# A change to a kernel

A Trainium2 kernel in raw Bass. Each change is traced through the code before it is run; then its result is given, and at the end why.

## The inputs

From the reference program:

~~~python
kernel_name = 'mk_gnn_resnorm_d1_gnn_r8_8547be'
_drawn_inputs = setup_inputs
def setup_inputs(seed: int=0):
    np.random.seed(seed)
    _w = jnp.asarray
    def _rec_inputs():
        import jax
        import jax.numpy as jnp
        _gk = jax.random.key(seed)
        x = -0.0001006 + 1 * jax.random.normal(jax.random.fold_in(_gk, 1), (12500, 96), jnp.float32)
        _s = jax.random.randint(jax.random.fold_in(_gk, 2), (200000,), 0, 12500, jnp.int32)
        _d = jax.random.randint(jax.random.fold_in(_gk, 3), (200000,), 0, 12500, jnp.int32)
        _loop = jnp.arange(12500, dtype=jnp.int32)
        src = jnp.concatenate([_s, _d, _loop])
        dst = jnp.concatenate([_d, _s, _loop])
        _o = jnp.argsort(dst, stable=True)
        src = src[_o]
        dst = dst[_o]
        edge_attr_96 = 5.93493e-05 + 1.00006 * jax.random.normal(jax.random.fold_in(_gk, 11), (412500, 96), jnp.float32)
        return (x, src, dst, edge_attr_96)
    x, src, dst, edge_attr_96 = _rec_inputs()
    def _L0_gnn_setup():
        import jax, jax.numpy as jnp
        import numpy as np
        N_NODES = 6250
        N_EDGES = 100000
        IN_DIM = 96
        NUM_HEADS = 8
        HEAD_DIM = IN_DIM // NUM_HEADS
        key = jax.random.key(seed)
        ks = jax.random.split(key, 11)
        s = 1.0 / np.sqrt(IN_DIM)
        return {'x': jax.random.normal(ks[0], (N_NODES, IN_DIM), dtype=jnp.float32), 'edge_index': jax.random.randint(ks[1], (2, N_EDGES), 0, N_NODES, dtype=jnp.int64), 'edge_attr': jax.random.normal(ks[2], (N_EDGES, IN_DIM), dtype=jnp.float32), 'Wq': jax.random.normal(ks[3], (IN_DIM, IN_DIM), dtype=jnp.float32) * s, 'bq': jax.random.normal(ks[4], (IN_DIM,), dtype=jnp.float32) * s, 'Wk': jax.random.normal(ks[5], (IN_DIM, IN_DIM), dtype=jnp.float32) * s, 'bk': jax.random.normal(ks[6], (IN_DIM,), dtype=jnp.float32) * s, 'We': jax.random.normal(ks[7], (IN_DIM, IN_DIM), dtype=jnp.float32) * s, 'be': jax.random.normal(ks[8], (IN_DIM,), dtype=jnp.float32) * s, 'Wv': jax.random.normal(ks[9], (IN_DIM, IN_DIM), dtype=jnp.float32) * s, 'bv': jax.random.normal(ks[10], (IN_DIM,), dtype=jnp.float32) * s}
    _L0_gnn_all = _L0_gnn_setup()
    _L0_gnn_in = {k: v for k, v in _L0_gnn_all.items() if k in ('Wq', 'bq', 'Wk', 'bk', 'We', 'be', 'Wv', 'bv')}
    del _L0_gnn_all
    return {'x': x, 'src': src, 'dst': dst, 'edge_attr_96': edge_attr_96, 'L0_gnn_Wq': _L0_gnn_in['Wq'], 'L0_gnn_bq': _L0_gnn_in['bq'], 'L0_gnn_Wk': _L0_gnn_in['Wk'], 'L0_gnn_bk': _L0_gnn_in['bk'], 'L0_gnn_We': _L0_gnn_in['We'], 'L0_gnn_be': _L0_gnn_in['be'], 'L0_gnn_Wv': _L0_gnn_in['Wv'], 'L0_gnn_bv': _L0_gnn_in['bv']}
def setup_inputs(seed=0):
    import zlib
    import numpy as np
    out = dict(_drawn_inputs(seed))
    spreads = {}
    factors = {}
    for name, (base, spread) in spreads.items():
        noise = np.random.default_rng([zlib.crc32(name.encode()), seed]).standard_normal(out[name].shape)
        drawn = base * np.exp(spread * noise) if base else spread * noise
        out[name] = jnp.asarray(drawn.astype(out[name].dtype))
    for name, factor in factors.items():
        out[name] = (out[name] * factor).astype(out[name].dtype)
    return out
~~~

## The kernel

This version passes the check below. Parts that the changes do not touch are left out, as marked.

~~~python
from contextlib import ExitStack
import concourse.bass as bass
from concourse import mybir
ALU = mybir.AluOpType
ACT = mybir.ActivationFunctionType
AX_X = mybir.AxisListType.X
F32 = mybir.dt.float32
BF16 = mybir.dt.bfloat16
I32 = mybir.dt.int32
I16 = mybir.dt.int16
P = 128
HEADS = 8
G = 8
GB = 4
CHUNK = P * G
WIN = 42
PER_WIN, PER_WIN_SHIFT = 1561, 16
PARTS = 3
SUM_LAG = 2
SEL = WIN * PARTS
SEL_READ = 127
RING = 4
HALF = RING // 2
ROUND = 8
IDX_RING = 16
IDX_GROUP = 4
IDX_AHEAD = 8
NP = 125
NP16 = 112
NQ16 = 96
BATCH = 4
NOWHERE = -1.0e6
def at_least(engine, sem, value):
    if not (isinstance(value, int) and value <= 0):
        engine.wait_ge(sem, value)
def run_steps(engine, step, chunks, lag, round_values=None, from_round=0, unroll=ROUND, ahead=0):
    rounds = (chunks - 1 - ahead) // unroll
    if from_round == 0:
        for s in range(unroll):
            step(s, s, None)
    with engine.Fori(1, rounds) as i:
        values = [None] * unroll if round_values is None else round_values(i)
        for u in range(unroll):
            step(i * unroll + u, u, values[u])
    for s in range(rounds * unroll, chunks + lag):
        step(s, s % unroll, None)
def run_batches(engine, step, batches, lag, shift=0, after_first=None, before_last=None):
# ... lines 48 to 59 left out
def gnn_kernel(nc, x, src, dst, edge_attr, Wq, bq, Wk, bk, We, be, Wv, bv, out):
    N, D = x.shape
    E = src.shape[0]
    HD = D // HEADS
    DA = D + 1
    DZ = D + HEADS
    C = (E + CHUNK - 1) // CHUNK
    DUP = C * CHUNK - E
    NQ = 100
    NJ = C // NQ
    FULL = NQ * NJ
    REST = C - FULL
    TURNS = NJ * G // GB
    TILES = N // NP
    N_PAD = N + 2 * WIN
    QSCALE = float(HD) ** -0.5
    EPS_LN = 1e-5
    assert 2 <= REST and E // CHUNK == C - 1 and NP * TILES == N and DUP % G == GB
    BATCHES = TILES // BATCH
    assert TILES % BATCH == 0 and BATCHES % 4 == 1
    assert all(d // WIN <= d * PER_WIN >> PER_WIN_SHIFT <= d // WIN + 1 for d in range(N))
# ... lines 81 to 83 left out
    kv_dram = nc.dram_tensor("kv_table", (N, 2 * D), F32)
    q_dram = nc.dram_tensor("q_table", (N_PAD * PARTS, D), BF16)
    dst16_dram = nc.dram_tensor("dst_by_chunk", (C * CHUNK,), I16)
    base_dram = nc.dram_tensor("chunk_base", (C,), I32)
    extra_dram = nc.dram_tensor("chunk_extra_windows", (C,), I32)
    with ExitStack() as ctx:
        def sb(name, shape, dt=F32):
            return ctx.enter_context(nc.sbuf_tensor(name, shape, dt))
        def sem(name):
            return ctx.enter_context(nc.semaphore(name))
        iota_i = sb("iota_i", [P, P], I32)
        part_i = sb("part_i", [P, 1], I32)
        iota = sb("iota", [P, P])
# ... lines 97 to 100 left out
        w_kvq = sb("w_kvq", [DA, 3 * D])
        w_e = sb("w_e", [DA, D])
        kv_mem = sb("kv", [P, RING * G * 2 * D])
        kv = kv_mem[:, :].rearrange("p (u g d) -> p u g d", g=G, d=2 * D)
        kv_out = kv_mem[:, 0:4 * BATCH * 2 * D].rearrange("p (u j d) -> p u j d", j=BATCH, d=2 * D)
        msg_mem = sb("msg", [P, 2 * G * DZ])
        msg = msg_mem[:, :].rearrange("p (u g f) -> p u g f", g=G, f=DZ)
        x_in = msg_mem[:, 0:4 * BATCH * D].rearrange("p (u j d) -> p u j d", j=BATCH, d=D)
        q_rest = sb("q_rest", [P, 2, BATCH, D])
        q_out = sb("q_out", [P, 4, BATCH, PARTS, D], BF16)
        pad_rows = sb("pad_rows", [N_PAD - N, PARTS * D], BF16)
        accT = sb("accT", [P, N_PAD])
        xT = accT[0:DA, 0:N]
# ... lines 114 to 124 left out
        extra_tab = sb("extra_tab", [1, C], I32)
        most = sb("most", [1, 1], I32)
        base_all = sb("base_all", [P, C], I32)
        minus_id = sb("minus_id", [SEL, C])
        rel = sb("rel", [P, C * G])
        ea = sb("ea", [P, RING, G, D])
        dst_b = sb("dst_b", [SEL, RING, CHUNK], I16)
        q_win = sb("q_win", [SEL_READ, RING, D], BF16)
        src_idx = sb("src_idx", [P, IDX_RING, G], I32)
        eaT = sb("eaT", [DA, CHUNK])
        away = sb("away", [SEL, CHUNK], BF16)
        ohT = sb("ohT", [SEL, 2, CHUNK], BF16)
        oh = sb("oh", [P, 2, G, WIN])
        kqe = sb("kqe", [P, G, D])
        raw_score = sb("raw_score", [P, G * HEADS])
        score = sb("score", [P, 2, G * HEADS])
        f_node_id = sb("f_node_id", [SEL, 1])
        f_ohT = sb("f_ohT", [SEL, CHUNK], BF16)
        f_rel = sb("f_rel", [P, G])
# ... lines 144 to 153 left out
        eaT_ps, e_ps, q_ps = [ctx.enter_context(nc.psum_tensor(name, [P, 1024], F32)) for name in ("eaT_ps", "e_ps", "q_ps")]
        sum_ps = [ctx.enter_context(nc.psum_tensor(f"sum_ps{i}", [P, 512], F32)) for i in range(2)]
        bank = [two[:, k * 512:(k + 1) * 512] for two in (eaT_ps, e_ps, q_ps) for k in range(2)] + [one[:, :] for one in sum_ps]
        def by_edge(ps):
            return ps[:, :].rearrange("p (b x) -> p b x", b=2)[:, :, 0:GB * D].rearrange("p b (g d) -> p b g d", d=D)
        def edge_rows(ps, g):
            return ps[:, g // GB * 512 + g % GB * D:g // GB * 512 + (g % GB + 1) * D]
        def in_banks(rows):
            return rows.rearrange("p (b g) d -> p b g d", b=2)
# ... lines 163 to 192 left out
        node_id_ready = sem("node_id_ready")
        dst_turned = sem("dst_turned")
        rel_made = sem("rel_made")
        most_ready = sem("most_ready")
# ... lines 197 to 208 left out
        ohT_built = sem("ohT_built")
        kq_done = sem("kq_done")
        kqe_done = sem("kqe_done")
        heads_summed = sem("heads_summed")
        score_ready = sem("score_ready")
        exp_done = sem("exp_done")
        msg_ready = sem("msg_ready")
        acc_added = sem("acc_added")
        f_ea_in = sem("f_ea_in")
        f_src_in = sem("f_src_in")
        f_dst_in = sem("f_dst_in")
        f_q_win_in = sem("f_q_win_in")
        f_kv_in = sem("f_kv_in")
# ... lines 222 to 229 left out
        f_kqe_done = sem("f_kqe_done")
        f_heads_summed = sem("f_heads_summed")
        f_score_ready = sem("f_score_ready")
        f_exp_done = sem("f_exp_done")
        f_msg_ready = sem("f_msg_ready")
        f_rel_set = sem("f_rel_set")
        f_oh_built = sem("f_oh_built")
        f_sums_ready = sem("f_sums_ready")
        f_acc_added = sem("f_acc_added")
        f_chunk_done = sem("f_chunk_done")
        f_chunk_done_act = sem("f_chunk_done_act")
        acc_turned = sem("acc_turned")
        x_res_in = [sem(f"x_res_in{i}") for i in range(4)]
# ... lines 243 to 257 left out
        NODE_PARTS = [(0, NP16), (NP16, NP)]
# ... lines 259 to 263 left out
        def landed(engine, sems, c, u, per_load):
            if isinstance(c, int):
                engine.wait_ge(sems[u], per_load * (c // RING + 1))
            else:
                engine.wait_ge(sems[u], (c - u) * (per_load // RING) + per_load)
        IN_TAB = "these tables hold a chunk's least destination and how many further windows it has"
        def load_bases(engine, first, count):
            return nc.values_load_multi_w_load_instructions(
                base_tab[0:1, bass.ds(first, count)], engines=(engine.engine,), min_val=0, max_val=N - 1,
                skip_runtime_bounds_check_because=IN_TAB)[1]
        def taken(engine, sem, value=1):
            engine.wait_ge(sem, value)
            engine.sem_clear(sem)
        f_looked = sem("f_looked")
        def further_pass(engine, chunk, every=None):
            reach = engine.value_load(most[0:1, 0:1], min_val=0, max_val=N // WIN + 1)
            with engine.If(reach > 0):
                with engine.Fori(0, C) as c:
                    if every is not None:
                        every(c)
                    extra = engine.value_load(extra_tab[0:1, bass.ds(c, 1)], min_val=0, max_val=N // WIN + 1)
                    with engine.If(extra > 0):
                        chunk(c, extra)
                    engine.sem_inc(f_looked, 1)
        def wait_all(engine, sems):
            for u in range(4):
                engine.wait_ge(sems[u], 32 * ((BATCHES - u + 3) // 4))
        def wait_batch(engine, sems, b, u):
            engine.wait_ge(sems[u], 32 * (b // 4 + 1) if isinstance(b, int) else (b - u) * 8 + 32)
        def within(node):
            return nc.s_assert_within(node, 0, N_PAD - WIN, skip_runtime_bounds_check_because=
                                      "a chunk's windows end with the one that holds its greatest destination or the next")
        def load_sources(engine, s, u):
            count = max(0, min(IDX_GROUP, C - s)) if isinstance(s, int) else IDX_GROUP
            whole = count - 1 if isinstance(s, int) and s + count == C else count
            if whole > 0:
                engine.dma_start(src_idx[:, u:u + whole, :], src[bass.ds(s * CHUNK, whole * CHUNK)].rearrange(
                    "(c p g) -> p c g", p=P, g=G)).then_inc(src_idx_in[u // IDX_GROUP], 16)
            if whole < count:
                engine.dma_start(src_idx[:, u + whole, :], src[E - CHUNK:E].rearrange(
                    "(p g) -> p g", g=G)).then_inc(src_idx_in[u // IDX_GROUP], 16)
        def load_x(engine, b, h):
            for lo, hi in NODE_PARTS:
                engine.dma_start(x_in[lo:hi, h, :, :], x_t[lo:hi, bass.ds(b * BATCH, BATCH), :]).then_inc(x_in_landed[h], 16)
        block = ctx.enter_context(nc.Block())
        @block.sync
        def _(sp):
            def node_batch(b, u):
                sp.wait_ge(kv_evac, (b + 1) * 2)
                for lo, hi in NODE_PARTS:
                    sp.dma_start(kv_t[lo:hi, bass.ds(b * BATCH, BATCH), :], kv_out[lo:hi, u, :, :]).then_inc(kv_stored[u], 16)
            for b in range(4):
                load_x(sp, b, b)
# ... lines 317 to 330 left out
            def load_queries(u, base):
                sp.dma_start(q_win[:, u, :], q_dram[bass.ds(base * PARTS, SEL_READ), :]).then_inc(q_win_in[u], 16)
            def load_destinations(s, h):
                count = min(HALF, C - s) if isinstance(s, int) else HALF
                sp.dma_start(dst_b[:, h * HALF:h * HALF + count, :], dst16_dram[bass.ds(s * CHUNK, count * CHUNK)].rearrange(
                    "(a c r) -> a c r", a=1, c=count).to_broadcast((SEL, count, CHUNK))).then_inc(dst_b_in[h], 16)
# ... lines 337 to 368 left out
            def first_edge_of(c):
                return nc.s_assert_within(c * CHUNK - (c // (C - 1)) * DUP, 0, E - CHUNK,
                                          skip_runtime_bounds_check_because="c is below C")
# ... lines 372 to 375 left out
            def further(c, extra):
                base = sp.value_load(base_tab[0:1, bass.ds(c, 1)], min_val=0, max_val=N - 1)
                first_edge = first_edge_of(c)
                sp.dma_start(ea[:, 0, :, :], edge_attr[bass.ds(first_edge, CHUNK), :].rearrange(
                    "(p g) d -> p g d", g=G)).then_inc(f_ea_in, 16)
                sp.dma_start(dst_b[:, 0, :], dst16_dram[bass.ds(c * CHUNK, CHUNK)].rearrange(
                    "(a r) -> a r", a=1).to_broadcast((SEL, CHUNK))).then_inc(f_dst_in, 16)
                sp.dma_start(q_win[0:SEL, 0, :], q_dram[bass.ds(base * PARTS, SEL), :]).then_inc(f_q_win_in, 16)
                with sp.Fori(0, extra) as j:
                    taken(sp, f_load_go)
                    row = within(base + (j + 1) * WIN)
                    sp.dma_start(q_win[0:SEL, 0, :], q_dram[bass.ds(row * PARTS, SEL), :]).then_inc(f_q_win_in, 16)
                taken(sp, f_chunk_done)
            def load_res(b, u):
                for lo, hi in NODE_PARTS:
                    sp.dma_start(x_res[lo:hi, u, :, :], x_t[lo:hi, bass.ds(b * BATCH, BATCH), :]).then_inc(x_res_in[u], 16)
# ... lines 392 to 396 left out
            def output(b, u):
                if not isinstance(b, int) or 1 <= b and b + 3 < BATCHES:
                    sp.wait_ge(res_added, b)
                    load_res(b + 3, (u + 3) % 4)
                if not isinstance(b, int) or b >= 2:
                    v = (u - 2) % 4
                    sp.wait_ge(y_ready, b - 1)
                    for lo, hi in NODE_PARTS:
                        sp.dma_start(out_t[lo:hi, bass.ds((b - 2) * BATCH, BATCH), :], y[lo:hi, v, :, :]).then_inc(y_stored[v], 16)
# ... lines 406 to 446 left out
            def step(s, u, _):
                slot = u % RING
                at_least(pool, msg_ready, s - RING + 1)
                if u % IDX_GROUP == 0:
                    if isinstance(s, int):
                        pool.wait_ge(src_idx_in[u // IDX_GROUP], 16 * (s // IDX_RING + 1 + (s + IDX_GROUP >= C)))
                    else:
                        pool.wait_ge(src_idx_in[u // IDX_GROUP], (s - u) * (16 // IDX_RING) + 16)
                pool.sem_inc(slots_taken, 1)
                for g in range(G):
                    pool.indirect_dma_start(kv[:, slot, g, :], None, kv_dram[:, :],
                                            bass.IndirectOffsetOnAxis(ap=src_idx[:, u, g:g + 1], axis=0)
                                            ).then_inc(kv_in[slot], 16)
# ... lines 460 to 466 left out
            def further(c, extra):
                pool.sem_inc(f_looked, 1)
# ... lines 469 to 476 left out
        def _(pe):
# ... lines 478 to 502 left out
            def turn_destinations():
                pe.wait_ge(dst_float, 1)
                for t in range(TURNS):
# ... lines 506 to 508 left out
                    for g in range(GB):
                        last = nc.tensor.transpose(bank[6 + t % 2][:, g * NQ:(g + 1) * NQ], rows[:, first + g, :], ident[0:NQ, 0:NQ])
                    last.then_inc(dst_turned, 1)
            for b in range(BATCHES + 1):
                node_batch(b, b % 4)
                if b == 8:
                    turn_destinations()
            def query_batch(b, u):
                at_least(pe, q_first_off, b - 3)
                for j in range(BATCH):
                    last = nc.tensor.matmul(bank[2 + u][0:NP, j * D:(j + 1) * D], xT[:, (b * BATCH + j) * NP:(b * BATCH + j + 1) * NP],
                                            w_kvq[:, 2 * D:3 * D], start=True, stop=True)
                last.then_inc(q_done, 1)
            pe.wait_ge(w_q_scaled, 1)
            pe.wait_ge(kv_evac, 2 * BATCHES)
            for b in range(BATCHES):
                query_batch(b, b % 4)
            pe.wait_ge(q_first_off, BATCHES)
            pe.wait_ge(rel_made, TURNS + 1)
            pe.wait_ge(w_e_in, 32)
            pe.wait_ge(ones_ready, 3)
            def step(s, u, _):
                u = u % RING
                n, w = s - SUM_LAG, (u - SUM_LAG) % 2
                whole = not isinstance(s, int) or s < C
                summing = not isinstance(s, int) or 0 <= n < C
                if whole:
                    if u % HALF == 0:
                        if isinstance(s, int):
                            pe.wait_ge(ea_in[u // HALF], 16 * (s // RING + 1))
                        else:
                            pe.wait_ge(ea_in[u // HALF], (s - u) * (16 // RING) + 16)
                    for g in range(G):
                        last = nc.tensor.transpose(eaT_ps[0:D, g * P:(g + 1) * P], ea[:, u, g, :], ident[:, :])
                    last.then_inc(pe_turned, 1)
                if summing:
                    pe.wait_ge(msg_ready, n + 1)
                    at_least(pe, acc_added, n - 1)
                    for g in range(G):
                        last = nc.tensor.matmul(sum_ps[w][0:DZ, 0:WIN], msg[:, w, g, :], oh[:, w, g, :],
                                                start=(g == 0), stop=(g == G - 1))
                if whole:
                    pe.wait_ge(ohT_built, s + 1)
                    at_least(pe, kqe_done, s)
                    landed(pe, q_win_in, s, u, 16)
                    sel = ohT[:, u % 2, :].rearrange("n (p g) -> n g p", g=G)
                    for g in range(G):
                        nc.tensor.matmul(edge_rows(q_ps, g), sel[:, g, :], q_win[0:SEL, u, :],
                                         start=(g % GB == 0), stop=(g % GB == GB - 1), skip_group_check=True)
                    pe.wait_ge(eaT_copied, s + 1)
                    for g in range(G):
                        last = nc.tensor.matmul(edge_rows(e_ps, g), eaT[:, g * P:(g + 1) * P], w_e[:, :],
                                                start=True, stop=True)
                last.then_inc(pe_projected, 1)
            run_steps(pe, step, C, SUM_LAG)
            def further(c, extra):
                sel = f_ohT[:, :].rearrange("n (p g) -> n g p", g=G)
                def add_queries(first):
# ... lines 567 to 607 left out
        def _(act):
# ... lines 609 to 638 left out
            def query_batch(b, u):
                if not isinstance(b, int) or b < BATCHES:
                    act.wait_ge(q_done, b + 1)
                    if not isinstance(b, int) or b >= 4:
                        wait_batch(act, q_stored, b - 4, u)
                    nc.scalar.copy(q_out[0:NP, u, :, 0, :], bank[2 + u][0:NP, 0:BATCH * D].rearrange(
                        "p (j d) -> p j d", d=D)).then_inc(q_first, 1)
                if not isinstance(b, int) or b >= 1:
                    act.wait_ge(q_first_off, b)
                    nc.scalar.copy(q_out[0:NP, (u - 1) % 4, :, 1, :], q_rest[0:NP, (u - 1) % 2, :, :]).then_inc(q_second, 1)
            run_batches(act, query_batch, BATCHES, 1, 1)
            act.wait_ge(node_id_ready, 1)
            def measure(s, u):
                if u % HALF == 0:
                    landed_half(act, s, u)
                at_least(act, ohT_built, s)
                nc.scalar.activation(away[:, :], dst_b[:, u, :], ACT.Abs, bias=minus_id[:, bass.ds(s, 1)]).then_inc(away_done, 1)
            def select(s, u):
                act.wait_ge(away_done, s + 1)
                nc.scalar.activation(ohT[:, u % 2, :], away[:, :], ACT.Relu, bias=1.0, scale=-1.0).then_inc(ohT_built, 1)
            def step(s, u, _):
                c, v = s - 1, (u - 1) % 2
                coming = not isinstance(s, int) or s + 1 < C
                if not isinstance(s, int) or s < C:
                    act.wait_ge(pe_turned, s + 1)
                    nc.scalar.copy(eaT[0:D, :], eaT_ps[0:D, :]).then_inc(eaT_copied, 1)
                if coming:
                    measure(s + 1, (u + 1) % RING)
                if not isinstance(s, int) or 0 <= c < C:
                    act.wait_ge(score_ready, c + 1)
                    nc.scalar.activation(msg[:, v, :, D:DZ],
                                         score[:, v, :].rearrange("p (g h) -> p g h", g=G), ACT.Exp).then_inc(exp_done, 1)
                if coming:
                    select(s + 1, (u + 1) % RING)
                if u % IDX_GROUP == 0:
                    load_sources(act, s + IDX_AHEAD, (u + IDX_AHEAD) % IDX_RING)
            measure(0, 0)
            select(0, 0)
            run_steps(act, step, C, 1, unroll=IDX_RING, ahead=IDX_AHEAD)
            def further(c, extra):
                taken(act, f_turned)
                nc.scalar.copy(eaT[0:D, :], eaT_ps[0:D, :]).then_inc(f_eaT_copied, 1)
                taken(act, f_score_ready)
                nc.scalar.activation(msg[:, 0, :, D:DZ], score[:, 0, :].rearrange("p (g h) -> p g h", g=G),
                                     ACT.Exp).then_inc(f_exp_done, 1)
                taken(act, f_chunk_done_act)
            act.wait_ge(most_ready, 1)
            further_pass(act, further)
            act.wait_ge(eps_set, 1)
            def output(b, u):
                if not isinstance(b, int) or 1 <= b <= BATCHES:
                    h = (u - 1) % 2
                    act.wait_ge(var_ready, b)
                    nc.scalar.activation(std[0:NP, h, :], mean_var[0:NP, h, :, 1], ACT.Sqrt, bias=eps[0:NP, 0:1]).then_inc(rooted, 1)
                if not isinstance(b, int) or b >= 2:
                    v = (u - 2) % 4
                    act.wait_ge(coef_ready, b - 1)
                    for j in range(BATCH):
                        last = nc.scalar.activation(y[0:NP, v, j, :], y[0:NP, v, j, :], ACT.Identity,
                                                    scale=std_inv[0:NP, v % 2, j:j + 1], bias=shift[0:NP, v % 2, j:j + 1])
                    last.then_inc(y_ready, 1)
            run_batches(act, output, BATCHES, 2)
        @block.vector
        def _(dve):
            nc.vector.memset(eps[:, :], EPS_LN).then_inc(eps_set, 1)
            dve.wait_ge(iota_made, 3)
            nc.vector.tensor_copy(iota[:, :], iota_i[:, :]).then_inc(ident_step, 1)
            nc.vector.tensor_copy(part[:, :], part_i[:, :]).then_inc(ident_step, 1)
            nc.vector.tensor_scalar(sel_row_i[:, :], sel_row_i[:, :], 9, None, ALU.logical_shift_right).then_inc(ident_step, 1)
            dve.wait_ge(ident_step, 3)
            nc.vector.tensor_copy(sel_row[:, :], sel_row_i[:, :]).then_inc(ident_step, 1)
            nc.vector.tensor_tensor(ident[:, :], iota[:, :], part[:, 0:1].to_broadcast((P, P)), ALU.is_equal).then_inc(ident_ready, 1)
            dve.wait_ge(w_kvq_in, 16 * 6)
            nc.vector.tensor_scalar(w_kvq[:, 2 * D:3 * D], w_kvq[:, 2 * D:3 * D], QSCALE, None, ALU.mult).then_inc(w_q_scaled, 1)
            rows = dst_nat.rearrange("q (j r) -> q j r", j=NJ)
            dve.wait_ge(dst_float, 1)
            nc.vector.tensor_reduce(lohi[0:NQ, 0, :], rows, AX_X, ALU.min).then_inc(range_step, 1)
            nc.vector.tensor_reduce(lohi[0:NQ, 1, :], rows, AX_X, ALU.max).then_inc(range_step, 1)
            dve.wait_ge(ends_in, 64)
            nc.vector.tensor_reduce(lohi_end[:, 0:1], dst_end_row[:, :], AX_X, ALU.min).then_inc(range_step, 1)
            nc.vector.tensor_reduce(lohi_end[:, 1:2], dst_end_row[:, :], AX_X, ALU.max).then_inc(range_step, 1)
            dve.wait_ge(range_step, 4)
            nc.vector.tensor_copy(lohi_i[0:NQ, 0, :], lohi[0:NQ, 0, :]).then_inc(range_step, 1)
# ... lines 722 to 724 left out
            dve.wait_ge(range_step, 8)
            nc.vector.tensor_scalar(lohi_i[0:NQ, 2, :], lohi_i[0:NQ, 2, :], PER_WIN, None, ALU.mult).then_inc(range_step, 1)
            nc.vector.tensor_scalar(lohi_end_i[:, 2:3], lohi_end_i[:, 2:3], PER_WIN, None, ALU.mult).then_inc(range_step, 1)
            dve.wait_ge(range_step, 10)
            nc.vector.tensor_scalar(lohi_i[0:NQ, 3, :], lohi_i[0:NQ, 2, :], PER_WIN_SHIFT, None, ALU.logical_shift_right).then_inc(range_step, 1)
            dve.wait_ge(range_step, 11)
            nc.vector.tensor_scalar(lohi_end_i[:, 3:4], lohi_end_i[:, 2:3], PER_WIN_SHIFT, None,
                                    ALU.logical_shift_right).then_inc(range_ready, 1)
            rel_v = rel[:, 0:FULL * G].rearrange("p (q j g) -> p q j g", j=NJ, g=G)
            for t in range(TURNS):
                j, first = t * GB // G, t * GB % G
                dve.wait_ge(dst_turned, t + 1)
                ps = bank[6 + t % 2][:, 0:GB * NQ].rearrange("p (g q) -> p q g", g=GB)
                nc.vector.tensor_copy(rel_v[:, :, j, first:first + GB], ps).then_inc(rel_made, 1)
            nc.vector.tensor_copy(rel[:, FULL * G:C * G], dst_end[:, :, :].rearrange("p c g -> p (c g)")).then_inc(rel_made, 1)
            dve.wait_ge(tabs_in, 48)
            nc.vector.tensor_reduce(most[:, :], extra_tab[:, :], AX_X, ALU.max).then_inc(most_ready, 1)
            dve.wait_ge(most_ready, 1)
            dve.wait_ge(rel_made, TURNS + 1)
            nc.vector.tensor_scalar(minus_id[:, :], base_all[0:SEL, :], sel_row[0:SEL, 0:1], -1.0,
                                    ALU.add, ALU.mult).then_inc(node_id_ready, 1)
            rel_cg = rel[:, :].rearrange("p (c g) -> p c g", g=G)
            nc.vector.tensor_tensor(rel_cg, rel_cg, base_all[:, :].unsqueeze(2).to_broadcast((P, C, G)),
                                    ALU.subtract).then_inc(node_id_ready, 1)
            dve.wait_ge(node_id_ready, 2)
            tail = (C - 1) * G
            nc.vector.memset(rel[0:DUP // G + 1, tail:tail + GB], NOWHERE).then_inc(node_id_ready, 1)
            nc.vector.memset(rel[0:DUP // G, tail + GB:tail + G], NOWHERE).then_inc(node_id_ready, 1)
            dve.wait_ge(node_id_ready, 4)
            def query_batch(b, u):
                if not isinstance(b, int) or b < BATCHES:
                    dve.wait_ge(q_first, b + 1)
                    at_least(dve, q_parts_ready, b - 1)
                    nc.vector.tensor_tensor(q_rest[0:NP, u % 2, :, :], bank[2 + u][0:NP, 0:BATCH * D].rearrange("p (j d) -> p j d", d=D),
                                            q_out[0:NP, u, :, 0, :], ALU.subtract).then_inc(q_first_off, 1)
                    nc.vector.memset(accT[:, b * BATCH * NP:(b + 1) * BATCH * NP], 0.0).then_inc(acc_zeroed, 1)
                if not isinstance(b, int) or b >= 1:
                    dve.wait_ge(q_second, b)
                    nc.vector.tensor_tensor(q_out[0:NP, (u - 1) % 4, :, 2, :], q_rest[0:NP, (u - 1) % 2, :, :],
                                            q_out[0:NP, (u - 1) % 4, :, 1, :], ALU.subtract).then_inc(q_parts_ready, 1)
            for b in range(BATCHES + 1):
                query_batch(b, b % 4)
            dve.wait_ge(acc_zeroed, 1 + BATCHES)
            def step(s, u, base):
                u = u % RING
                n, h = s - SUM_LAG, u % 2
                scoring = not isinstance(s, int) or s < C
                dve.wait_ge(pe_projected, s + 1)
                if scoring:
                    landed(dve, kv_in, s, u, 16 * G)
                    nc.vector.tensor_tensor(in_banks(kqe[:, :, :]), in_banks(kv[:, u, :, 0:D]), by_edge(q_ps), ALU.mult).then_inc(kq_done, 1)
                    nc.vector.tensor_tensor(oh[:, h, :, :], iota[:, 0:WIN].unsqueeze(1).to_broadcast((P, G, WIN)),
                                            rel[:, bass.ds(s * G, G)].unsqueeze(2).to_broadcast((P, G, WIN)), ALU.is_equal)
                    dve.wait_ge(kq_done, s + 1)
                    nc.vector.tensor_tensor(in_banks(kqe[:, :, :]), in_banks(kqe[:, :, :]), by_edge(e_ps), ALU.mult).then_inc(kqe_done, 1)
                if not isinstance(s, int) or 0 <= n < C:
                    if base is None:
                        base = dve.value_load(base_tab[0:1, bass.ds(n, 1)], min_val=0, max_val=N - 1)
                    at_least(dve, acc_added, n)
                    acc = accT[0:DZ, bass.ds(base, WIN)]
                    nc.vector.tensor_tensor(acc, sum_ps[h][0:DZ, 0:WIN], acc, ALU.add).then_inc(acc_added, 1)
                if scoring:
                    dve.wait_ge(kqe_done, s + 1)
                    nc.vector.tensor_reduce(raw_score[:, :], kqe[:, :, :].rearrange("p g (h d) -> p (g h) d", d=HD),
                                            AX_X, ALU.add).then_inc(heads_summed, 1)
                    dve.wait_ge(heads_summed, s + 1)
                    nc.vector.tensor_scalar(score[:, h, :], raw_score[:, :], -5.0, 5.0, ALU.max, ALU.min).then_inc(score_ready, 1)
                    dve.wait_ge(exp_done, s + 1)
                    nc.vector.tensor_tensor(msg[:, h, :, 0:D].rearrange("p g (h d) -> p g h d", d=HD),
                                            kv[:, u, :, D:2 * D].rearrange("p g (h d) -> p g h d", d=HD),
                                            msg[:, h, :, D:DZ].unsqueeze(3).to_broadcast((P, G, HEADS, HD)),
                                            ALU.mult).then_inc(msg_ready, 1)
            run_steps(dve, step, C, SUM_LAG, lambda i: load_bases(dve, i * ROUND - SUM_LAG, ROUND))
            def further(c, extra):
                base = dve.value_load(base_tab[0:1, bass.ds(c, 1)], min_val=0, max_val=N - 1)
                def find_queries():
                    taken(dve, f_id_set)
                    nc.vector.tensor_tensor(f_ohT[:, :], dst_b[:, 0, :], f_node_id[:, 0:1].to_broadcast((SEL, CHUNK)),
                                            ALU.is_equal).then_inc(f_ohT_built, 1)
                    taken(dve, f_q_added)
                nc.vector.tensor_scalar(f_node_id[:, :], minus_id[:, bass.ds(c, 1)], -1.0, None, ALU.mult).then_inc(f_id_set, 1)
                taken(dve, f_dst_in, 16)
                find_queries()
                with dve.Fori(0, extra) as j:
                    dve.sem_inc(f_load_go, 1)
                    nc.vector.tensor_scalar(f_node_id[:, :], f_node_id[:, :], float(WIN), None, ALU.add).then_inc(f_id_set, 1)
                    find_queries()
                dve.wait_ge(f_kv_in, (c + 1) * (16 * G))
                nc.vector.tensor_tensor(in_banks(kqe[:, :, :]), in_banks(kv[:, 0, :, 0:D]), by_edge(q_ps), ALU.mult).then_inc(f_kq_done, 1)
                taken(dve, f_kq_done)
                taken(dve, f_e_ready)
                nc.vector.tensor_tensor(in_banks(kqe[:, :, :]), in_banks(kqe[:, :, :]), by_edge(e_ps), ALU.mult).then_inc(f_kqe_done, 1)
                taken(dve, f_kqe_done)
                nc.vector.tensor_reduce(raw_score[:, :], kqe[:, :, :].rearrange("p g (h d) -> p (g h) d", d=HD),
                                        AX_X, ALU.add).then_inc(f_heads_summed, 1)
                taken(dve, f_heads_summed)
                nc.vector.tensor_scalar(score[:, 0, :], raw_score[:, :], -5.0, 5.0, ALU.max, ALU.min).then_inc(f_score_ready, 1)
                taken(dve, f_exp_done)
                nc.vector.tensor_tensor(msg[:, 0, :, 0:D].rearrange("p g (h d) -> p g h d", d=HD),
                                        kv[:, 0, :, D:2 * D].rearrange("p g (h d) -> p g h d", d=HD),
                                        msg[:, 0, :, D:DZ].unsqueeze(3).to_broadcast((P, G, HEADS, HD)),
                                        ALU.mult).then_inc(f_msg_ready, 1)
                nc.vector.tensor_copy(f_rel[:, :], rel[:, bass.ds(c * G, G)]).then_inc(f_rel_set, 1)
                taken(dve, f_rel_set)
                with dve.Fori(0, extra) as j:
                    nc.vector.tensor_scalar(f_rel[:, :], f_rel[:, :], float(-WIN), None, ALU.add).then_inc(f_rel_set, 1)
                    taken(dve, f_rel_set)
                    nc.vector.tensor_tensor(f_oh[:, :, :], iota[:, 0:WIN].unsqueeze(1).to_broadcast((P, G, WIN)),
                                            f_rel[:, :].unsqueeze(2).to_broadcast((P, G, WIN)),
                                            ALU.is_equal).then_inc(f_oh_built, 1)
                    taken(dve, f_sums_ready)
                    acc = accT[0:DZ, bass.ds(within(base + (j + 1) * WIN), WIN)]
                    nc.vector.tensor_tensor(acc, sum_ps[0][0:DZ, 0:WIN], acc, ALU.add).then_inc(f_acc_added, 1)
            further_pass(dve, further)
            def output(b, u):
                h, v, w = u % 2, (u - 1) % 4, (u - 2) % 2
                first = not isinstance(b, int) or b < BATCHES
                second = not isinstance(b, int) or 1 <= b <= BATCHES
# ... lines 843 to 845 left out
                if first:
                    dve.wait_ge(acc_turned, b + 1)
                    nc.vector.tensor_scalar(zi, sums[:, :, D:DZ], 1e-6, None, ALU.add).then_inc(z_step, 1)
                if first:
                    dve.wait_ge(z_step, 2 * b + 1)
# ... lines 851 to 878 left out
_INS = ['x', 'src', 'dst', 'edge_attr_96', 'L0_gnn_Wq', 'L0_gnn_bq', 'L0_gnn_Wk', 'L0_gnn_bk',
        'L0_gnn_We', 'L0_gnn_be', 'L0_gnn_Wv', 'L0_gnn_bv']
def kernel(**inputs):
# ... lines 882 to 887 left out
    for name in _INS:
        a = _np.ascontiguousarray(inputs[name])
        arrays[f"in_{name}_dram"] = a
        args.append(nc.dram_tensor(f"in_{name}_dram", a.shape, _mybir.dt.from_np(a.dtype), kind="ExternalInput").ap())
    args.append(nc.dram_tensor("out_0_dram", inputs["x"].shape, _mybir.dt.float32, kind="ExternalOutput").ap())
# ... lines 893 to 896 left out
~~~

## The check

Each version is built for the chip and then run in the instruction-level simulator with its race detector on. The run must end, and the outputs must be finite and agree with the reference within bounds. A version can fail by a data race, a semaphore race, a deadlock, NaN or inf, wrong values, a read of memory that it has not written, or a refusal by the build. The simulator fills memory that was never written with NaN and refuses most reads of bytes that still belong to an earlier tile.

## Change 1, to the kernel above

~~~diff
--- before.py
+++ after.py
@@ -16,7 +16,7 @@
 WIN = 42
 PER_WIN, PER_WIN_SHIFT = 1561, 16
 PARTS = 3
-SUM_LAG = 2
+SUM_LAG = 3
 SEL = WIN * PARTS
 SEL_READ = 127
 RING = 4
@@ -71,7 +71,7 @@
     REST = C - FULL
     TURNS = NJ * G // GB
     TILES = N // NP
-    N_PAD = N + 2 * WIN
+    N_PAD = N + 3 * WIN
     QSCALE = float(HD) ** -0.5
     EPS_LN = 1e-5
     assert 2 <= REST and E // CHUNK == C - 1 and NP * TILES == N and DUP % G == GB
@@ -104,7 +104,7 @@
         kv = kv_mem[:, :].rearrange("p (u g d) -> p u g d", g=G, d=2 * D)
         kv_out = kv_mem[:, 0:4 * BATCH * 2 * D].rearrange("p (u j d) -> p u j d", j=BATCH, d=2 * D)
         msg_mem = sb("msg", [P, 2 * G * DZ])
-        msg = msg_mem[:, :].rearrange("p (u g f) -> p u g f", g=G, f=DZ)
+        msg = msg_mem[:, :].rearrange("p (k g f) -> p k g f", g=G, f=DZ)
         x_in = msg_mem[:, 0:4 * BATCH * D].rearrange("p (u j d) -> p u j d", j=BATCH, d=D)
         q_rest = sb("q_rest", [P, 2, BATCH, D])
         q_out = sb("q_out", [P, 4, BATCH, PARTS, D], BF16)
@@ -134,7 +134,14 @@
         eaT = sb("eaT", [DA, CHUNK])
         away = sb("away", [SEL, CHUNK], BF16)
         ohT = sb("ohT", [SEL, 2, CHUNK], BF16)
-        oh = sb("oh", [P, 2, G, WIN])
+        end_rel = sb("end_rel", [P, C, 2])
+        end_mask = sb("end_mask", [P, C, 2, G], BF16)
+        ones = sb("ones", [P, 1])
+        beyond = sb("beyond", [1, C])
+        oh = sb("oh", [P, 2, 2, WIN])
+        weight = sb("weight", [P, 2, G * HEADS])
+        end_msg = sb("end_msg", [P, 2, 2, DZ])
+        f_covered = sb("f_covered", [P, G])
         kqe = sb("kqe", [P, G, D])
         raw_score = sb("raw_score", [P, G * HEADS])
         score = sb("score", [P, 2, G * HEADS])
@@ -212,6 +219,11 @@
         heads_summed = sem("heads_summed")
         score_ready = sem("score_ready")
         exp_done = sem("exp_done")
+        weights_split = sem("weights_split")
+        end_msg_ready = sem("end_msg_ready")
+        ends_step = sem("ends_step")
+        inner_counted = sem("inner_counted")
+        reach_step = sem("reach_step")
         msg_ready = sem("msg_ready")
         acc_added = sem("acc_added")
         f_ea_in = sem("f_ea_in")
@@ -233,6 +245,7 @@
         f_exp_done = sem("f_exp_done")
         f_msg_ready = sem("f_msg_ready")
         f_rel_set = sem("f_rel_set")
+        f_covered_set = sem("f_covered_set")
         f_oh_built = sem("f_oh_built")
         f_sums_ready = sem("f_sums_ready")
         f_acc_added = sem("f_acc_added")
@@ -276,12 +289,12 @@
             engine.sem_clear(sem)
         f_looked = sem("f_looked")
         def further_pass(engine, chunk, every=None):
-            reach = engine.value_load(most[0:1, 0:1], min_val=0, max_val=N // WIN + 1)
+            reach = engine.value_load(most[0:1, 0:1], min_val=0, max_val=N // WIN + 2)
             with engine.If(reach > 0):
                 with engine.Fori(0, C) as c:
                     if every is not None:
                         every(c)
-                    extra = engine.value_load(extra_tab[0:1, bass.ds(c, 1)], min_val=0, max_val=N // WIN + 1)
+                    extra = engine.value_load(extra_tab[0:1, bass.ds(c, 1)], min_val=0, max_val=N // WIN + 2)
                     with engine.If(extra > 0):
                         chunk(c, extra)
                     engine.sem_inc(f_looked, 1)
@@ -292,7 +305,7 @@
             engine.wait_ge(sems[u], 32 * (b // 4 + 1) if isinstance(b, int) else (b - u) * 8 + 32)
         def within(node):
             return nc.s_assert_within(node, 0, N_PAD - WIN, skip_runtime_bounds_check_because=
-                                      "a chunk's windows end with the one that holds its greatest destination or the next")
+                                      "a chunk's windows end at most two behind the one that holds its greatest destination")
         def load_sources(engine, s, u):
             count = max(0, min(IDX_GROUP, C - s)) if isinstance(s, int) else IDX_GROUP
             whole = count - 1 if isinstance(s, int) and s + count == C else count
@@ -525,6 +538,8 @@
                 query_batch(b, b % 4)
             pe.wait_ge(q_first_off, BATCHES)
             pe.wait_ge(rel_made, TURNS + 1)
+            pe.wait_ge(ends_step, 7)
+            nc.tensor.matmul(bank[7][0:1, 0:C], ones[:, :], base_all[:, :].bitcast(F32), start=True, stop=True).then_inc(inner_counted, 1)
             pe.wait_ge(w_e_in, 32)
             pe.wait_ge(ones_ready, 3)
             def step(s, u, _):
@@ -542,11 +557,11 @@
                         last = nc.tensor.transpose(eaT_ps[0:D, g * P:(g + 1) * P], ea[:, u, g, :], ident[:, :])
                     last.then_inc(pe_turned, 1)
                 if summing:
-                    pe.wait_ge(msg_ready, n + 1)
+                    pe.wait_ge(end_msg_ready, n + 1)
                     at_least(pe, acc_added, n - 1)
-                    for g in range(G):
-                        last = nc.tensor.matmul(sum_ps[w][0:DZ, 0:WIN], msg[:, w, g, :], oh[:, w, g, :],
-                                                start=(g == 0), stop=(g == G - 1))
+                    for k in range(2):
+                        last = nc.tensor.matmul(sum_ps[w][0:DZ, 0:WIN], end_msg[:, w, k, :], oh[:, w, k, :],
+                                                start=(k == 0), stop=(k == 1))
                 if whole:
                     pe.wait_ge(ohT_built, s + 1)
                     at_least(pe, kqe_done, s)
@@ -666,8 +681,7 @@
                     measure(s + 1, (u + 1) % RING)
                 if not isinstance(s, int) or 0 <= c < C:
                     act.wait_ge(score_ready, c + 1)
-                    nc.scalar.activation(msg[:, v, :, D:DZ],
-                                         score[:, v, :].rearrange("p (g h) -> p g h", g=G), ACT.Exp).then_inc(exp_done, 1)
+                    nc.scalar.activation(weight[:, v, :], score[:, v, :], ACT.Exp).then_inc(exp_done, 1)
                 if coming:
                     select(s + 1, (u + 1) % RING)
                 if u % IDX_GROUP == 0:
@@ -701,6 +715,7 @@
         @block.vector
         def _(dve):
             nc.vector.memset(eps[:, :], EPS_LN).then_inc(eps_set, 1)
+            nc.vector.memset(ones[:, :], 1.0).then_inc(ends_step, 1)
             dve.wait_ge(iota_made, 3)
             nc.vector.tensor_copy(iota[:, :], iota_i[:, :]).then_inc(ident_step, 1)
             nc.vector.tensor_copy(part[:, :], part_i[:, :]).then_inc(ident_step, 1)
@@ -738,8 +753,6 @@
                 nc.vector.tensor_copy(rel_v[:, :, j, first:first + GB], ps).then_inc(rel_made, 1)
             nc.vector.tensor_copy(rel[:, FULL * G:C * G], dst_end[:, :, :].rearrange("p c g -> p (c g)")).then_inc(rel_made, 1)
             dve.wait_ge(tabs_in, 48)
-            nc.vector.tensor_reduce(most[:, :], extra_tab[:, :], AX_X, ALU.max).then_inc(most_ready, 1)
-            dve.wait_ge(most_ready, 1)
             dve.wait_ge(rel_made, TURNS + 1)
             nc.vector.tensor_scalar(minus_id[:, :], base_all[0:SEL, :], sel_row[0:SEL, 0:1], -1.0,
                                     ALU.add, ALU.mult).then_inc(node_id_ready, 1)
@@ -747,10 +760,28 @@
             nc.vector.tensor_tensor(rel_cg, rel_cg, base_all[:, :].unsqueeze(2).to_broadcast((P, C, G)),
                                     ALU.subtract).then_inc(node_id_ready, 1)
             dve.wait_ge(node_id_ready, 2)
-            tail = (C - 1) * G
-            nc.vector.memset(rel[0:DUP // G + 1, tail:tail + GB], NOWHERE).then_inc(node_id_ready, 1)
-            nc.vector.memset(rel[0:DUP // G, tail + GB:tail + G], NOWHERE).then_inc(node_id_ready, 1)
-            dve.wait_ge(node_id_ready, 4)
+            tail, split = (C - 1) * G, DUP // G
+            nc.vector.tensor_copy(rel[0:split + 1, tail:tail + GB],
+                                  rel[0:split + 1, tail + GB:tail + GB + 1].to_broadcast((split + 1, GB))).then_inc(node_id_ready, 1)
+            dve.wait_ge(node_id_ready, 3)
+            first_mask, last_mask = end_mask[:, :, 0, :], end_mask[:, :, 1, :]
+            for k in range(2):
+                nc.vector.tensor_copy(end_rel[:, :, k:k + 1], rel_cg[:, :, k * (G - 1):k * (G - 1) + 1]).then_inc(ends_step, 1)
+                nc.vector.tensor_tensor(end_mask[:, :, k, :], rel_cg, rel_cg[:, :, k * (G - 1):k * (G - 1) + 1].to_broadcast((P, C, G)),
+                                        ALU.is_equal)
+            dve.wait_ge(ends_step, 3)
+            nc.vector.tensor_tensor(last_mask, last_mask, first_mask, ALU.is_gt).then_inc(ends_step, 1)
+            dve.wait_ge(ends_step, 4)
+            inner = base_all[:, :].bitcast(F32)
+            nc.vector.tensor_reduce(inner, end_mask[:, :, :, :].rearrange("p c k g -> p c (k g)"), AX_X, ALU.add).then_inc(ends_step, 1)
+            dve.wait_ge(ends_step, 5)
+            nc.vector.tensor_scalar(inner, inner, G - 0.5, None, ALU.is_lt).then_inc(ends_step, 1)
+            dve.wait_ge(ends_step, 6)
+            nc.vector.memset(inner[0:split, C - 1:C], 0.0).then_inc(ends_step, 1)
+            for rows, lo, hi in ((split + 1, 0, GB), (split, GB, G)):
+                nc.vector.memset(end_mask[0:rows, C - 1, :, lo:hi], 0.0)
+                nc.vector.memset(rel[0:rows, tail + lo:tail + hi], NOWHERE).then_inc(node_id_ready, 1)
+            dve.wait_ge(node_id_ready, 5)
             def query_batch(b, u):
                 if not isinstance(b, int) or b < BATCHES:
                     dve.wait_ge(q_first, b + 1)
@@ -764,17 +795,34 @@
                                             q_out[0:NP, (u - 1) % 4, :, 1, :], ALU.subtract).then_inc(q_parts_ready, 1)
             for b in range(BATCHES + 1):
                 query_batch(b, b % 4)
+            dve.wait_ge(inner_counted, 1)
+            nc.vector.tensor_tensor(beyond[:, :], bank[7][0:1, 0:C], extra_tab[:, :], ALU.add).then_inc(reach_step, 1)
+            dve.wait_ge(reach_step, 1)
+            nc.vector.tensor_scalar(beyond[:, :], beyond[:, :], 0.5, None, ALU.is_gt).then_inc(reach_step, 1)
+            dve.wait_ge(reach_step, 2)
+            nc.vector.scalar_tensor_tensor(extra_tab[:, :], extra_tab[:, :], 1.0, beyond[:, :], ALU.add, ALU.mult).then_inc(reach_step, 1)
+            dve.wait_ge(reach_step, 3)
+            nc.vector.tensor_reduce(most[:, :], extra_tab[:, :], AX_X, ALU.max).then_inc(most_ready, 1)
             dve.wait_ge(acc_zeroed, 1 + BATCHES)
+            def split_messages(k, u, weights, done):
+                values = kv[:, u, :, D:2 * D].rearrange("p g (h d) -> p g h d", d=HD)
+                made = nc.vector.tensor_tensor(msg[:, k, :, 0:D].rearrange("p g (h d) -> p g h d", d=HD), values,
+                                               weights.unsqueeze(3).to_broadcast((P, G, HEADS, HD)), ALU.mult)
+                if done is not None:
+                    made.then_inc(done, 1)
             def step(s, u, base):
                 u = u % RING
-                n, h = s - SUM_LAG, u % 2
+                n, m, h = s - SUM_LAG, s - 1, u % 2
                 scoring = not isinstance(s, int) or s < C
                 dve.wait_ge(pe_projected, s + 1)
                 if scoring:
                     landed(dve, kv_in, s, u, 16 * G)
                     nc.vector.tensor_tensor(in_banks(kqe[:, :, :]), in_banks(kv[:, u, :, 0:D]), by_edge(q_ps), ALU.mult).then_inc(kq_done, 1)
-                    nc.vector.tensor_tensor(oh[:, h, :, :], iota[:, 0:WIN].unsqueeze(1).to_broadcast((P, G, WIN)),
-                                            rel[:, bass.ds(s * G, G)].unsqueeze(2).to_broadcast((P, G, WIN)), ALU.is_equal)
+                if not isinstance(s, int) or 0 <= m < C:
+                    nc.vector.tensor_tensor(oh[:, 1 - h, :, :], iota[:, 0:WIN].unsqueeze(1).to_broadcast((P, 2, WIN)),
+                                            end_rel[:, bass.ds(m, 1), :].rearrange("p c k -> p (c k)").unsqueeze(2).to_broadcast((P, 2, WIN)),
+                                            ALU.is_equal)
+                if scoring:
                     dve.wait_ge(kq_done, s + 1)
                     nc.vector.tensor_tensor(in_banks(kqe[:, :, :]), in_banks(kqe[:, :, :]), by_edge(e_ps), ALU.mult).then_inc(kqe_done, 1)
                 if not isinstance(s, int) or 0 <= n < C:
@@ -782,18 +830,27 @@
                         base = dve.value_load(base_tab[0:1, bass.ds(n, 1)], min_val=0, max_val=N - 1)
                     at_least(dve, acc_added, n)
                     acc = accT[0:DZ, bass.ds(base, WIN)]
-                    nc.vector.tensor_tensor(acc, sum_ps[h][0:DZ, 0:WIN], acc, ALU.add).then_inc(acc_added, 1)
+                    nc.vector.tensor_tensor(acc, sum_ps[1 - h][0:DZ, 0:WIN], acc, ALU.add).then_inc(acc_added, 1)
                 if scoring:
                     dve.wait_ge(kqe_done, s + 1)
                     nc.vector.tensor_reduce(raw_score[:, :], kqe[:, :, :].rearrange("p g (h d) -> p (g h) d", d=HD),
                                             AX_X, ALU.add).then_inc(heads_summed, 1)
                     dve.wait_ge(heads_summed, s + 1)
                     nc.vector.tensor_scalar(score[:, h, :], raw_score[:, :], -5.0, 5.0, ALU.max, ALU.min).then_inc(score_ready, 1)
+                if not isinstance(s, int) or 0 <= m < C:
+                    dve.wait_ge(msg_ready, m + 1)
+                    nc.vector.tensor_reduce(end_msg[:, 1 - h, :, :], msg[:, :, :, :].rearrange("p k g f -> p k f g"),
+                                            AX_X, ALU.add).then_inc(end_msg_ready, 1)
+                if scoring:
                     dve.wait_ge(exp_done, s + 1)
-                    nc.vector.tensor_tensor(msg[:, h, :, 0:D].rearrange("p g (h d) -> p g h d", d=HD),
-                                            kv[:, u, :, D:2 * D].rearrange("p g (h d) -> p g h d", d=HD),
-                                            msg[:, h, :, D:DZ].unsqueeze(3).to_broadcast((P, G, HEADS, HD)),
-                                            ALU.mult).then_inc(msg_ready, 1)
+                    at_least(dve, end_msg_ready, s)
+                    nc.vector.tensor_tensor(msg[:, :, :, D:DZ],
+                                            weight[:, h, :].rearrange("p (g h) -> p g h", g=G).unsqueeze(1).to_broadcast((P, 2, G, HEADS)),
+                                            end_mask[:, bass.ds(s, 1), :, :].rearrange("p c k g -> p (c k) g").unsqueeze(3).to_broadcast((P, 2, G, HEADS)),
+                                            ALU.mult).then_inc(weights_split, 1)
+                    dve.wait_ge(weights_split, s + 1)
+                    split_messages(0, u, msg[:, 0, :, D:DZ], None)
+                    split_messages(1, u, msg[:, 1, :, D:DZ], msg_ready)
             run_steps(dve, step, C, SUM_LAG, lambda i: load_bases(dve, i * ROUND - SUM_LAG, ROUND))
             def further(c, extra):
                 base = dve.value_load(base_tab[0:1, bass.ds(c, 1)], min_val=0, max_val=N - 1)
@@ -824,7 +881,16 @@
                                         kv[:, 0, :, D:2 * D].rearrange("p g (h d) -> p g h d", d=HD),
                                         msg[:, 0, :, D:DZ].unsqueeze(3).to_broadcast((P, G, HEADS, HD)),
                                         ALU.mult).then_inc(f_msg_ready, 1)
-                nc.vector.tensor_copy(f_rel[:, :], rel[:, bass.ds(c * G, G)]).then_inc(f_rel_set, 1)
+                masks = end_mask[:, bass.ds(c, 1), :, :].rearrange("p c k g -> p (c k) g")
+                nc.vector.tensor_tensor(f_covered[:, :], masks[:, 0, :], masks[:, 1, :], ALU.add).then_inc(f_covered_set, 1)
+                taken(dve, f_covered_set)
+                nc.vector.scalar_tensor_tensor(f_covered[:, :], rel[:, bass.ds(c * G, G)], float(WIN), f_covered[:, :],
+                                               ALU.is_lt, ALU.mult).then_inc(f_covered_set, 1)
+                taken(dve, f_covered_set)
+                nc.vector.scalar_tensor_tensor(f_rel[:, :], f_covered[:, :], NOWHERE, rel[:, bass.ds(c * G, G)],
+                                               ALU.mult, ALU.add).then_inc(f_rel_set, 1)
+                taken(dve, f_rel_set)
+                nc.vector.tensor_scalar(f_rel[:, :], f_rel[:, :], float(WIN), None, ALU.add).then_inc(f_rel_set, 1)
                 taken(dve, f_rel_set)
                 with dve.Fori(0, extra) as j:
                     nc.vector.tensor_scalar(f_rel[:, :], f_rel[:, :], float(-WIN), None, ALU.add).then_inc(f_rel_set, 1)
@@ -833,7 +899,7 @@
                                             f_rel[:, :].unsqueeze(2).to_broadcast((P, G, WIN)),
                                             ALU.is_equal).then_inc(f_oh_built, 1)
                     taken(dve, f_sums_ready)
-                    acc = accT[0:DZ, bass.ds(within(base + (j + 1) * WIN), WIN)]
+                    acc = accT[0:DZ, bass.ds(within(base + j * WIN), WIN)]
                     nc.vector.tensor_tensor(acc, sum_ps[0][0:DZ, 0:WIN], acc, ALU.add).then_inc(f_acc_added, 1)
             further_pass(dve, further)
             def output(b, u):
~~~

### Trace

1. Hunks in order.
- `SUM_LAG` goes from 2 to 3 and `N_PAD` from N+84 to N+126 (pad_rows, accT, q_table).
- `msg` keeps its bytes; its first index becomes k (first or last destination of a partition's eight edges).
- New buffers: end_rel, end_mask, ones, beyond, weight, end_msg, f_covered. `oh` shrinks to [P,2,2,42].
- New semaphores: weights_split, end_msg_ready, ends_step, inner_counted, reach_step, f_covered_set.
- The further pass has wider bounds, and the `within` text changes.
- PE: a count matmul into bank[7]; sums of two matmuls over end_msg and oh.
- ACT: Exp writes weight.
- DVE setup: `most` moves; masks are built, base_all is reused as fp32 `inner`, and tail memsets follow.
- DVE steps: reach arithmetic, split messages, reduction into end_msg, acc from `sum_ps[1 - h]`.
- DVE further: covered edges are moved to NOWHERE, and acc starts at `base + j * WIN`.

2. Sizes. C = 403, DUP = 403·1024 − 412500 = 172, split = 21, tail = 3216. pad_rows has 126 partitions, which is legal. end_mask takes 12896 bytes, end_rel 3224, end_msg 1664, beyond 1612 and weight 512, while `oh` gives back 2016. Several buffers are left out, so no total can be formed.

3. Loop indices. rounds = 402//8 = 50, so dynamic rounds 1..49 cover s = 8..399 and the static tail covers 400..405. At s = 405, n = 402. load_bases starts at i·8−3, which is 5 for i = 1, and that is n at s = 8. Parity: DVE writes `oh[1-h]` and `end_msg[1-h]` for m = s−1, so slot m%2. PE reads w = (u−3)%2 = n%2. acc uses sum_ps[1-h], and (s−1)%2 = (s−3)%2. All agree.

4. Can the step protocol deadlock? PE step s waits `end_msg_ready` for n+1 = s−2. That value is produced by DVE step s−2, which needs `pe_projected` s−1 from PE step s−2. At s = 10, PE needs 8, given in DVE step 8. In that step the reduction waits msg_ready m+1 = 8, from DVE step 7. There is no cycle.

5. Are slots overwritten early? DVE step s writes end_msg and oh for m = s−1, last used for m−2 = s−3, which PE step s reads. `dve.wait_ge(pe_projected, s + 1)` follows those matmuls on PE, and the Trainium skill's TensorE page says matmuls complete in program order. sum_ps[w] held n−2, and `at_least(pe, acc_added, n - 1)` covers its read. These are closed.

6. Is msg safe with one set? Weights for s are written after `at_least(dve, end_msg_ready, s)`, which means that the reduction of s−1 ended. `weights_split, s + 1` precedes both products. The reduction waits msg_ready, carried by the second product, with the first product ahead of it on the same queue. ACT writes weight[c%2] after score_ready c+1, and DVE step c−2 had already waited for its weights_split. Closed.

7. The count matmul. bank[7] is sum_ps[1], 403 columns in one bank. PE has waited `rel_made, TURNS + 1`, so the last read of the turned destinations is over. `beyond` reads it after inner_counted, and PE writes sum_ps[1] for n = 1 only after end_msg_ready 2, later on DVE. base_all is overwritten after `node_id_ready, 2`, when minus_id and rel have been made. ones is written by the memset and counted in ends_step. Closed.

8. DVE mask setup, counted by hand. The ones memset makes ends_step 1. The emitted order for k = 0, 1 is: copy end_rel[0] (+1, so 2), compare into end_mask k = 0 (no increment), copy end_rel[1] (+1, so 3), compare into end_mask k = 1 (no increment). Next come `dve.wait_ge(ends_step, 3)` and
`nc.vector.tensor_tensor(last_mask, last_mask, first_mask, ALU.is_gt)`.
Does value 3 cover the second compare? The third increment belongs to the copy of end_rel[1], issued before that compare. The compare therefore writes end_mask[:, :, 1, :] and the very next DVE engine instruction reads and overwrites the same bytes, with nothing waiting for the compare. The first compare stands ahead of the copy that gives 3, so first_mask is covered.

9. Does queue order on one engine close this? The Trainium skill's VectorE page says that the per-op drain does not make a same-engine read-after-write safe, and it measured stale tail elements with no semaphore between two consecutive ops. A wait on an earlier instruction's increment proves nothing about the later compare. The printed code around it gives a wait to such pairs: rel's subtraction is followed by `node_id_ready, 2`, kq_done precedes the second product, and the is_gt itself increments to 4 before the reduction waits for 4. The read of last_mask is unordered, on every schedule.

10. The rest of that setup. ends_step: is_gt 4, reduce 5, is_lt 6, memset 7, matching PE's wait of 7. node_id_ready: 2 earlier, the copy 3, two rel memsets 5, matching the final wait. The end_mask memsets follow the waits for 4 and 5, so they come after is_gt and the reduction; their two column ranges are disjoint. The first step reads end_mask many waited instructions later.

11. Reach and further values. beyond > 0.5 holds where inner destinations or extra windows exist, and extra becomes (extra+1)·beyond, each step waited. Covered edges get NOWHERE, then f_rel is raised by WIN and lowered at j = 0, so window j starts at base + j·WIN, matching acc. SP still loads one further window, up to base + extra·WIN, for which the third pad window exists. The PE further body is partly left out and is not judged.

12. Weighing. Slots, counts and arithmetic hold up as far as printed. One fault stands: the second compare into end_mask and the in-place is_gt behind it have no wait between them, since ends_step 3 is met by the earlier copy. It sits in the setup, ahead of every chunk, and is independent of data. The forecast is a data race on end_mask between two Vector instructions.

Verdict before the run: it fails with a data race (chance of passing: 7 in 100).

### Result

The version failed with a data race.

~~~text
RaceCondition: Single-core race (core 0)
READ(end_mask) without proper synchronization with prior op WRITE(end_mask) which is DVE instruction #36, but this READ is only synchronized with DVE instructions through #35.
Prior Instruction I-4284 : DVE TensorTensor out=[dt.bfloat16@end_mask_set+8:[[6448, 128], [16, 403], [1, 8]]] in=[dt.float32@rel_set:[[3224, 128], [1, 3224]], dt.float32@rel_set+7:[[3224, 128], [8, 403], [0, 8]]] op=AluOpType.is_equal 
Current Instruction I-4286 : DVE TensorTensor wait:S[ends_step]>=3 out=[dt.bfloat16@end_mask_set+8:[[6448, 128], [16, 403], [1, 8]]] in=[dt.bfloat16@end_mask_set+8:[[6448, 128], [16, 403], [1, 8]], dt.bfloat16@end_mask_set:[[6448, 128], [16, 403], [1, 8]]] op=AluOpType.is_gt  update:S[ends_step]++1
~~~

## Trying a fix

Steps 8 and 9 found it: WRITE I-4284 (#36) is the k = 1 compare into `end_mask`, READ I-4286 is the in-place `is_gt`, and `ends_step` 3 reaches only #35, the second `end_rel` copy. The increment belongs on each compare; all counts then stay.

~~~diff
--- before.py
+++ after.py
@@ -767,7 +767,7 @@
             first_mask, last_mask = end_mask[:, :, 0, :], end_mask[:, :, 1, :]
             for k in range(2):
-                nc.vector.tensor_copy(end_rel[:, :, k:k + 1], rel_cg[:, :, k * (G - 1):k * (G - 1) + 1]).then_inc(ends_step, 1)
+                nc.vector.tensor_copy(end_rel[:, :, k:k + 1], rel_cg[:, :, k * (G - 1):k * (G - 1) + 1])
                 nc.vector.tensor_tensor(end_mask[:, :, k, :], rel_cg, rel_cg[:, :, k * (G - 1):k * (G - 1) + 1].to_broadcast((P, C, G)),
-                                        ALU.is_equal)
+                                        ALU.is_equal).then_inc(ends_step, 1)
             dve.wait_ge(ends_step, 3)
             nc.vector.tensor_tensor(last_mask, last_mask, first_mask, ALU.is_gt).then_inc(ends_step, 1)
~~~

Value 3 now arrives with the second compare, so `is_gt` is ordered after both compares and both `end_rel` copies, which precede it on the queue. The later values 4 to 7 and PE's wait for 7 are unchanged, and no space is added. What remains is a fault the early stop hid, in the partly printed further pass or in the numbers; the printed slots and counts argue against one. Chance of passing: 83 in 100.

The patched version passed the check.

The run confirms that the moved increments close the race and that nothing behind it fails on these inputs; the patched version was not run on a chip. The patch cures the fault and gives up nothing of the change: the wait is the same, and only what the value 3 stands for is different. The copies into `end_rel` lose their own increment but stay ahead of counted compares. The printed lines show no other place to mend.

## Why change 1 failed

The rule that decides the case is from the VectorE page of the Trainium skill: the drain does not make a same-engine read-after-write safe. Before the change there was no mask to read here; the two rel memsets that stood in this place were each counted and then waited for.

A chip may be exposed too: the page measured stale columns on trn2 where a copy read only the tail of the tile that the previous op had just written, while here the reader starts at the first element. This pair was not run on a chip.

The trace in hindsight. Steps 8 and 9 decided the case, and both hold: one gave the count, the other the rule.

The patched version settles the open doubts in the simulator: the sizes fit, and the lag of 3 holds, as does the reach arithmetic as far as these inputs use it. Step 11 left the PE part of `further` unjudged because its lines are partly left out, and rested nothing on it. The run showed no second fault.

To carry over. When code on the Vector engine counts only some of its instructions and a read relies on that count alone, check that the awaited value is given by the instruction whose output is read next or by a compute instruction or an explicit drain queued behind it on that engine. An increment from an instruction queued ahead of the writer does not cover the write.
